# A change to a kernel

A Trainium2 kernel in raw Bass. Each change is traced through the code before it is run; then its result is given, and at the end why.

## The inputs

From the reference program:

~~~python
kernel_name = 'mk_audio_tower_d1_tok_audfeat2048_r4_aa2db9'
~~~

The reference program's inputs, by name, type and shape:

~~~text
x: float32 [64, 750, 1]
L0_tok_W: float32 [512, 128]
L0_tok_b: float32 [512]
L0_attn_Wq: float32 [512, 512]
L0_attn_Wk: float32 [512, 512]
L0_attn_Wv: float32 [512, 512]
L0_attn_Wo: float32 [512, 512]
L0_ffn_w_gate_up: float32 [4096, 512]
L0_ffn_w_down: float32 [512, 2048]
~~~

## The kernel

This version passes the check below. Parts that the changes do not touch are left out, as marked.

~~~python
from contextlib import ExitStack
import concourse.bass as bass
from concourse import mybir
F32 = mybir.dt.float32
F32R = mybir.dt.float32r
ALU = mybir.AluOpType
ACT = mybir.ActivationFunctionType
AX_X = mybir.AxisListType.X
P = 128
B, SEQ = 64, 750
PATCH, STRIDE = 128, 64
NPOS = len(range(0, SEQ - PATCH + 1, STRIDE))
TOK = NPOS * B
NT = TOK // P
D, H, HD = 512, 16, 32
KT = D // P
# ... lines 17 to 19 left out
INTER = 2048
NB = INTER // P
FW = 2 * KT * P + D
BR = 32
EPS = 1e-5
# ... lines 25 to 31 left out
PROJECT = [("k", 0), ("q", 0), ("k", 1), ("q", 1), ("k", 2), ("q", 2), ("v", 0), ("v", 1), ("v", 2),
           ("k", 3), ("q", 3), ("k", 4), ("q", 4), ("v", 3), ("v", 4)]
ROTATE = [item for item in PROJECT if item[0] != "v"]
ROT = 4
NORMS = [(0, t) for t in range(NT)] + [(1, t) for t in (1, 0, 2, 4, 3)]
LN2 = {t: n for n, (ln, t) in enumerate(NORMS) if ln == 1}
UNITS = [(0, 1, (0, 4), (7, 6, 5, 4)), (0, 0, (0, 4), (3, 2, 1, 0)), (0, 2, (0, 2), (9, 8)),
         (1, 2, (2, 4), (9, 8)), (1, 4, (0, 4), (7, 6, 5, 4)), (1, 3, (0, 4), (3, 2, 1, 0))]
VALUES = [(unit[0], i) for unit in UNITS for i in unit[3]]
WO = [1, 0, 2, 4, 3]
POOL_SCORES = [(0, 5), (0, 7), (0, 9), (1, 5), (1, 7)]
POOL_VALUES = [(0, 9), (0, 8), (1, 8), (1, 7), (1, 4)]
SOFTMAX = [(0, 0, (0, 10)), (0, 1, (0, 8)), (0, 1, (8, 10)),
           (1, 0, (0, 10)), (1, 1, (0, 10))]
MASKED = [step for step in SOFTMAX if step[1] == 1]
LN1_BANK = [5, 6]
# ... lines 48 to 54 stand in the diff
UP = (((5, 2 * P), (6, 2 * P)), ((6, 0), (0, 0)))
DOWN = ((0, 1), (2, 3, 4))
SLOTS = 4
# ... lines 58 to 63 stand in the diff
def audio_tower(nc, patches, w_tok, b_tok, w_k, w_q, w_v, w_o, w_ffn, consts, regroup, out):
    ctx = ExitStack()
    with ctx:
        def sb(name, shape, dt=F32, stack=ctx):
            return stack.enter_context(nc.sbuf_tensor(name, shape, dt))
        def sem(name):
            return ctx.enter_context(nc.semaphore(name))
        def f32(ap):
            return ap.bitcast(F32)
        ps = ctx.enter_context(nc.psum_tensor("ps", [P, 8, 512], F32))
        const = sb("const", [P, CONSTS])
        at, cut = 0, {}
        for name, width in CUTS.items():
            cut[name] = const[:, at:at + width]
            at += width
        stage = sb("stage", [P, 4, 2048])
# ... lines 80 to 98 stand in the diff
        wgu = sb("wgu", [P, 2, 2, 2 * KT * P], F32R)
        wd = sb("wd", [P, 2, 2, D], F32R)
        ob = sb("ob", [P, 3, D])
        silu = sb("silu", [P, 2, 3 * P])
        rot_mem = ExitStack()
        rot_cos = sb("rot_cos", [P, 2, D], F32, rot_mem)
        rot_sin = sb("rot_sin", [P, 2, D], F32, rot_mem)
# ... lines 106 to 114 stand in the diff
        pat = sb("pat", [P, 2, TOK], F32R, embed_mem)
        wtok_raw = sb("wtok_raw", [P, D], F32, embed_mem)
        wtok = sb("wtok", [P, 2, D], F32R, embed_mem)
        bias_raw = sb("bias_raw", [2 * BR, D], F32, embed_mem)
        bias_hi = sb("bias_hi", [2 * BR, D], F32R, embed_mem)
# ... lines 120 to 128 left out
        dma_pat, dma_tok, dma_bias, dma_const = sem("dma_pat"), sem("dma_tok"), sem("dma_bias"), sem("dma_const")
        dma_stage = [sem(f"dma_stage{n}") for n in range(4)]
        rot_gone = [sem(f"rot_gone{n}") for n in range(ROT)]
        dma_kq = [sem(f"dma_kq{t}") for t in range(NT)]
        v_gone = [sem(f"v_gone{n}") for n in range(2)]
        dma_v = [sem(f"dma_v{g}") for g in range(NG)]
        dma_out, dma_wo = sem("dma_out"), sem("dma_wo")
# ... lines 136 to 142 stand in the diff
        xnT_mm, xT_hi, xT_lo = sem("xnT_mm"), sem("xT_hi"), sem("xT_lo")
        project_mm, rot_read, rot_sum, v_sb = sem("project_mm"), sem("rot_read"), sem("rot_sum"), sem("v_sb")
        score_pool, score_sum = sem("score_pool"), sem("score_sum")
# ... lines 146 to 155 stand in the diff
        def mm3(pe, dst, lhs, rhs, first, last):
            for n, (a, b) in enumerate(((0, 0), (0, 1), (1, 0))):
                ins = pe.matmul(dst, lhs[a], rhs[b], start=first and n == 0, stop=last and n == 2)
            return ins
        def rotated(eng, g, i):
            for t in ((0, 1, 2), (3, 4, 2))[g][:i // 4 + 1]:
# ... lines 162 to 172 stand in the diff
            if x == 1 and k >= KT - 2:
                eng.wait_ge(wkq_lo[1], KT - 2)
                eng.wait_ge(wq_lo_late, k - (KT - 3))
            else:
                eng.wait_ge(wkq_lo[x], k + 1)
        def key_products(eng, g, i):
            if g:
                eng.wait_ge(pv_mm, VALUES.index((g - 1, i)) + 1)
# ... lines 181 to 187 left out
        def stage_count(p, i, slot):
            before = (slot < SLOTS - 1) + p * NB // SLOTS
            return i * (16 // SLOTS) + (16 * (before + 1) - slot * (16 // SLOTS))
        def store(eng, t, q, buffer):
            g, i = QUADRANTS[t][q]
            eng.dma_start(out[GB * g:GB * (g + 1), i, :], ob[GB * q:GB * (q + 1), buffer, :]).then_inc(dma_out, 16)
        block = ctx.enter_context(nc.Block())
        @block.sync
        def _(sp):
            sp.dma_start(pat_raw[:, :], patches).then_inc(dma_pat, 16)
            sp.dma_start(wtok_raw[:, :], w_tok).then_inc(dma_tok, 16)
            sp.dma_start(bias_raw[:, :], b_tok.broadcast_to([2 * BR, D])).then_inc(dma_bias, 16)
            sp.dma_start(stage[:, 0, :], w_k).then_inc(dma_stage[0], 16)
            sp.dma_start(const[:, :], consts).then_inc(dma_const, 16)
            sp.dma_start(stage[:, 1, :], w_q).then_inc(dma_stage[1], 16)
            sp.dma_start(stage[:, 2, :], w_v).then_inc(dma_stage[2], 16)
            def leave(x, t, buffer, done):
                for q, (g, i) in enumerate(QUADRANTS[t]):
                    sp.dma_start(regroup["kqv".index(x), g, :, :, i, :].rearrange("h b n -> b h n"),
                                 buffer[GB * q:GB * (q + 1)].rearrange("p (h n) -> p h n", h=NQ)).then_inc(done, 16)
            def enter(x, t, g, done):
                dst = {"k": k_all, "q": q_all, "v": v_all}[x]
                own = [i for group, i in QUADRANTS[t] if group == g]
                at = slice(own[0], own[-1] + 1)
                sp.dma_start(dst[:, g, at, :], regroup["kqv".index(x), g].rearrange("h b i n -> (h b) i n")[:, at, :])\
                  .then_inc(done, 16)
            def pair(t):
                items = [ROTATE.index((x, t)) for x in "kq"]
                for n in items:
                    sp.wait_ge(rot_sum, n + 1)
                    leave(ROTATE[n][0], t, rot[:, n % ROT], rot_gone[n % ROT])
                for n in items:
                    sp.wait_ge(rot_gone[n % ROT], 64 * (n // ROT + 1))
                    for g in sorted({g for g, _ in QUADRANTS[t]}):
                        enter(ROTATE[n][0], t, g, dma_kq[t])
            def value_out(t):
                sp.wait_ge(v_sb, t + 1)
                leave("v", t, v_out[:, t % 2], v_gone[t % 2])
            def value_in(t):
                sp.wait_ge(v_gone[t % 2], 64 * (t // 2 + 1))
                for g in sorted({g for g, _ in QUADRANTS[t]}):
                    enter("v", t, g, dma_v[g])
            def block_load(i):
                slot = i % SLOTS
                sp.dma_start(stage[:, slot, 0:FW], w_ffn[i]).then_inc(dma_stage[slot], 16)
            def tile_out(p, u, quarters):
                sp.wait_ge(out_sb[p], u + 1)
# ... lines 235 to 242 left out
            value_out(0)
            value_out(1)
            value_in(0)
            value_in(1)
# ... lines 247 to 278 stand in the diff
                tile_out(Z, u, range(NQ // 2))
            sp.wait_ge(dma_out, 16 * NQ * NT)
        @block.gpsimd
        def _(pool):
            def low(dst, src, hi, done):
                pool.tensor_tensor(dst, src, f32(hi), ALU.subtract).then_inc(done, 1)
            def lo_kq(x, k):
# ... lines 286 to 297 stand in the diff
                pool.wait_ge(rot_read, n + 1)
                if n >= ROT:
                    pool.wait_ge(rot_gone[n % ROT], 64 * (n // ROT))
                pool.tensor_tensor(rot[:, n % ROT], rot_cos[:, n % 2], rot_sin[:, n % 2], ALU.add).then_inc(rot_sum, 1)
            def scores(g, i):
                rotated(pool, g, i)
                key_products(pool, g, i).then_inc(score_pool, 1)
            def values(g, i):
                pool.wait_ge(probs, 1 + [m[0] == g and i in range(*m[2]) for m in MASKED].index(True))
# ... lines 307 to 321 stand in the diff
            lo_kq(0, 0)
            power(1)
            lo_kq(0, 1)
            lo_kq(0, 2)
            power(2)
# ... lines 327 to 335 left out
            rotation_sum(4)
            lo_v(1)
            rotation_sum(5)
            lo_v(2)
            lo_v(3)
# ... lines 341 to 378 stand in the diff
                act.activation(dst, src, ACT.Copy).then_inc(done, 1)
            def embedded(t):
                act.wait_ge(tok_mm, t + 1)
                act.activation(h[:, t], ps[:, t, :], ACT.Copy).then_inc(h_sb, 1)
            def hi_kq(x, k):
                act.wait_ge(dma_stage[x], 16)
                split_hi(wkq[x][:, 0, k], stage[:, x, D * k:D * (k + 1)], wkq_hi[x])
# ... lines 386 to 392 stand in the diff
                split_hi(xT[:, 0, :, P * t:P * (t + 1)],
                         ps[:, ln_bank(n), :].rearrange("p (k n) -> p k n", k=KT), xT_hi)
            def values_out(t):
                n = PROJECT.index(("v", t))
                act.wait_ge(project_mm, n + 1)
                if t >= 2:
                    act.wait_ge(v_gone[t % 2], 64 * (t // 2))
                act.activation(v_out[:, t % 2], ps[:, PROJECT_BANK[n % len(PROJECT_BANK)], :], ACT.Copy).then_inc(v_sb, 1)
            def exponential(n):
                part = slice(*SOFTMAX[n][2])
                act.wait_ge(exp_in, n + 1)
                act.activation(pr[:, part], pr[:, part], ACT.Exp).then_inc(exp_out, 1)
            def hi_attn(u):
                act.wait_ge(pv_mm, VALUES.index((UNITS[u][0], UNITS[u][3][-1])) + 1)
# ... lines 407 to 417 stand in the diff
            split_hi(wtok[:, 0], wtok_raw[:, :], wtok_hi)
            act.wait_ge(dma_bias, 16)
            split_hi(bias_hi[:, :], bias_raw[:, :], bias_high)
            embedded(0)
# ... lines 422 to 438 left out
            hi_xT(4)
            for t in range(NT - 2):
                values_out(t)
            exponential(0)
            exponential(1)
# ... lines 444 to 487 stand in the diff
                first_pass(i)
            hi_attn(3)
            hi_attn(4)
            first_pass(12)
            hi_attn(5)
            hi_xT(LN2[2])
# ... lines 494 to 518 stand in the diff
                    store(act, FIRST[Z] + u, q, u)
        @block.vector
        def _(dve):
            steps = [0]
            def step(ins):
                steps[0] += 1
                ins.then_inc(dve_step, 1)
                dve.wait_ge(dve_step, steps[0])
            def statistics(n):
                ln, t = NORMS[n]
                if ln == 0:
                    dve.wait_ge(h_sb, t + 1)
                else:
                    dve.wait_ge(wo_mm, WO.index(t) + 1)
# ... lines 533 to 544 stand in the diff
                                  ALU.subtract, ALU.mult).then_inc(xn_ready, 1)
# ... lines 546 to 552 stand in the diff
                n, at = ROTATE.index((x, t)), PROJECT.index((x, t))
                dve.wait_ge(project_mm, at + 1)
                if n >= 2:
                    dve.wait_ge(rot_sum, n - 1)
                src = ps[:, PROJECT_BANK[at % len(PROJECT_BANK)], :].rearrange("p (h a d) -> p h a d", h=H, a=2)
# ... lines 558 to 560 left out
                for a in range(2):
                    last = dve.tensor_tensor(by_sin[:, :, a], src[:, :, 1 - a], repeated(sin[:, a], 1, H), ALU.mult)
                last.then_inc(rot_read, 1)
            def scores(g, i):
                if (g, i) in POOL_SCORES:
                    dve.wait_ge(score_pool, POOL_SCORES.index((g, i)) + 1)
# ... lines 567 to 569 left out
                dve.tensor_reduce(sm[:, i, :, 0:i + 1].rearrange("p h j -> p j h"),
                                  products(i).rearrange("p j (h d) -> p j h d", d=HD),
                                  AX_X, ALU.add).then_inc(score_sum, 1)
            def rows(x, part):
                return x[:, slice(*part)].rearrange("p i h j -> p (i h) j")
            def softmax_in(n):
# ... lines 576 to 585 left out
                dve.scalar_tensor_tensor(rows(pr, part), rows(sm, part), -BIG, repeated(flat, 2, NPOS),
                                         ALU.max, ALU.subtract).then_inc(exp_in, 1)
            def softmax_out(n):
# ... lines 589 to 593 left out
                last = dve.tensor_tensor(rows(pr, part), rows(pr, part), repeated(inverse, 2, NPOS), ALU.mult)
                if masked:
                    last.then_inc(probs, 1)
# ... lines 597 to 613 left out
            def values(g, *queries):
                values_arrived(dve, g)
                for i in queries:
                    dve.wait_ge(probs, 1 + [m[0] == g and i in range(*m[2]) for m in MASKED].index(True))
                    value_products(dve, g, i).then_inc(pv_dve, 1)
# ... lines 619 to 621 left out
            dve.tensor_tensor(pat[:, 1], pat_raw[:, :], f32(pat[:, 0]), ALU.subtract).then_inc(pat_lo, 1)
            dve.wait_ge(wtok_hi, 1)
            dve.tensor_tensor(wtok[:, 1], wtok_raw[:, :], f32(wtok[:, 0]), ALU.subtract).then_inc(wtok_lo, 1)
# ... lines 625 to 665 left out
            softmax_in(1)
            softmax_in(2)
            softmax_out(1)
            values(0, 7, 6)
# ... lines 670 to 707 stand in the diff
                    dve.wait_ge(dma_out, 16 * NQ * TILES[A])
# ... lines 709 to 750 stand in the diff
            statistics(LN2[4])
            first_pass(13)
            low(LN2[2])
            normalise(LN2[4])
            statistics(LN2[3])
# ... lines 756 to 765 stand in the diff
            second_pass(1, 1)
            with dve.Fori(0, NB // SLOTS - 1) as n:
                for u in range(SLOTS):
                    second_pass(SLOTS * n + (u + 2), (u + 2) % SLOTS)
            second_pass(NB - 2, 2, next_gu=False)
# ... lines 771 to 774 left out
        def _(pe):
            pe.wait_ge(share_set, 1)
            pe.wait_ge(wtok_hi, 1)
            def embed(t):
# ... lines 779 to 785 left out
                pe.matmul(ps[:, t, :], share[:, :], bias[:, :], start=False, stop=True).then_inc(tok_mm, 1)
            def read_out(stage, n):
                if stage == "embedding":
                    pe.wait_ge(h_sb, n + 1)
                if stage == "projection":
                    x, t = n
                    if x == "v":
                        pe.wait_ge(v_sb, t + 1)
                    else:
                        pe.wait_ge(rot_read, ROTATE.index(n) + 1)
                if stage == "unit":
                    pe.wait_ge(attn_sb, n + 1)
# ... lines 798 to 804 stand in the diff
                    read_out(*last)
                for k in range(KT):
                    ins = pe.transpose(ps[:, ln_bank(n), P * k:P * (k + 1)], xn[:, n % 2, P * k:P * (k + 1)], cut["ident"])
# ... lines 808 to 814 stand in the diff
                elif bank < NT:
                    read_out("embedding", bank)
# ... lines 817 to 823 stand in the diff
                              [w[:, a, k] for a in range(2)], k == 0, k == KT - 1)
                ins.then_inc(project_mm, 1)
            def value_sums(u, last):
                g, t, (a, b), queries = UNITS[u]
                read_out(*last)
                for i in queries:
# ... lines 830 to 836 stand in the diff
                pe.wait_ge(attn_sb, units)
                read_out(*last)
                for k in range(KT):
                    ins = pe.matmul(ps[:, WO_BANK[t], :], attn[:, k, P * t:P * (t + 1)], wo[:, k],
                                    start=k == 0, stop=k == KT - 1)
                ins.then_inc(wo_mm, 1)
# ... lines 843 to 849 left out
            transposes(2, ("norm", 0))
            for n in range(1, 6):
                project(n)
            transposes(3, ("norm", 1))
            transposes(4, ("norm", 2))
# ... lines 855 to 928 stand in the diff
    patches = np.concatenate([xs[GB * g:GB * (g + 1), STRIDE * i:STRIDE * i + PATCH].T
                              for tile in QUADRANTS for g, i in tile], axis=1)
    def k_major(w):
        w = np.asarray(w)
        return w.T.reshape(-1, P, w.shape[0]).transpose(1, 0, 2)
    gate_up = k_major(L0_ffn_w_gate_up).reshape(P, KT, 2, NB, P).transpose(3, 0, 2, 1, 4).reshape(NB, P, 2 * KT * P)
    down = np.asarray(L0_ffn_w_down).T.reshape(NB, P, D)
# ... lines 936 to 966 left out
~~~

## The check

Each version is built for the chip and then run in the instruction-level simulator with its race detector on. The run must end, and the outputs must be finite and agree with the reference within bounds. A version can fail by a data race, a semaphore race, a deadlock, NaN or inf, wrong values, a read of memory that it has not written, or a refusal by the build. The simulator fills memory that was never written with NaN and refuses most reads of bytes that still belong to an earlier tile.

## Change 1, to the kernel above

~~~diff
--- before.py
+++ after.py
@@ -48,7 +48,7 @@
 PROJECT_BANK = [7, 0, 1, 2, 3, 4]
 UNIT_BANK = [5, 6, 2, 3, 4, 2]
 WO_BANK = {1: 0, 0: 1, 2: 7, 4: 3, 3: 7}
-LN2_BANK = {1: 5, 0: 6, 2: 4, 4: 2, 3: 3}
+LN2_BANK = {1: 3, 0: 4, 2: 4, 4: 2, 3: 3}
 A, Z = 0, 1
 FIRST, TILES = (0, 2), (2, 3)
 GATE = (((5, 0), (6, 0)), ((5, 0), (7, 0)))
@@ -58,6 +58,8 @@
 def ln_bank(n):
     ln, t = NORMS[n]
     return LN2_BANK[t] if ln else LN1_BANK[n % 2]
+def split_number(n):
+    return sum(ln == 0 or t in range(FIRST[Z], NT) for ln, t in NORMS[:n + 1])
 def columns(unit):
     _, t, (a, b), _ = UNITS[unit]
     return slice(P * t + GB * a, P * t + GB * b)
@@ -80,19 +82,21 @@
         wo_mem = ExitStack()
         wo = sb("wo", [P, KT, D], F32, wo_mem)
         wo_mem.close()
-        wvo = sb("wvo", [P, 2, KT, D], F32R)
-        attn_mem = ExitStack()
-        attn = sb("attn", [P, KT, TOK], F32, attn_mem)
-        attn_mem.close()
+        wv = sb("wv", [P, 2, KT, D], F32R)
+        whole_mem = ExitStack()
+        whole = sb("whole", [P, 2, KT, TOK], F32, whole_mem)
+        whole_mem.close()
+        attn, xf = whole[:, 0], whole[:, 1, :, 0:2 * P]
         xT = sb("xT", [P, 2, KT, TOK], F32R)
+        gu = sb("gu", [P, 2, 3 * P])
         h = sb("h", [P, NT, D])
         xn = sb("xn", [P, 2, D])
         stats = sb("stats", [P, NT, 6])
         mv = sb("mv", [P, NT, 2])
-        var = sb("var", [P, NT, 1])
+        var, half = sb("var", [P, NT, 1]), sb("half", [P, NT, 1])
         neghalf = sb("neghalf", [P, 1])
         warm = sb("warm", [P, 1])
-        rs0, rs1, rs2, rstd = (sb(n, [P, NT, 1]) for n in ("rs0", "rs1", "rs2", "rstd"))
+        rs0, rs1, rstd = (sb(n, [P, NT, 1]) for n in ("rs0", "rs1", "rstd"))
         qk_mem = ExitStack()
         wkq = [sb(n, [P, 2, KT, D], F32R, qk_mem) for n in ("wk", "wq")]
         qk_mem.close()
@@ -106,9 +110,8 @@
         rot = sb("rot", [P, ROT, D], F32, rot_mem)
         v_out = sb("v_out", [P, 2, D], F32, rot_mem)
         rot_mem.close()
-        gu = sb("gu", [P, 2, 3 * P])
         hT = sb("hT", [P, 2, 2, 3 * P], F32R)
-        sb("fill", [P, (4 + ROT + 2) * D - 6 * P - 12 * P])
+        sb("fill", [P, (4 + ROT + 2) * D - 12 * P])
         k_all, q_all, v_all = (sb(n, [P, NG, NPOS, DH]) for n in ("k_all", "q_all", "v_all"))
         embed_mem = ExitStack()
         pat_raw = sb("pat_raw", [P, TOK], F32, embed_mem)
@@ -136,7 +139,7 @@
         pat_hi, pat_lo, wtok_hi, wtok_lo = sem("pat_hi"), sem("pat_lo"), sem("wtok_hi"), sem("wtok_lo")
         wkq_hi, wkq_lo = [sem("wk_hi"), sem("wq_hi")], [sem("wk_lo"), sem("wq_lo")]
         wq_lo_late = sem("wq_lo_late")
-        wvo_hi, wvo_lo = sem("wvo_hi"), sem("wvo_lo")
+        wv_hi, wv_lo = sem("wv_hi"), sem("wv_lo")
         share_set, neghalf_set = sem("share_set"), sem("neghalf_set")
         bias_high, bias_low = sem("bias_high"), sem("bias_low")
         tok_mm, h_sb, ln_mv, ln_var, ln_pow, xn_ready = (sem(n) for n in ("tok_mm", "h_sb", "ln_mv", "ln_var", "ln_pow", "xn_ready"))
@@ -146,10 +149,10 @@
         exp_in, exp_out = sem("exp_in"), sem("exp_out")
         probs, pv_dve, pv_pool, pv_mm = sem("probs"), sem("pv_dve"), sem("pv_pool"), sem("pv_mm")
         attn_sb, wo_mm = sem("attn_sb"), sem("wo_mm")
-        wgu_hi, wgu_lo, wd_hi, wd_lo, gu_mm, silu_done, gu_prod, hT_hi, hT_lo, down_mm, out_sb = (
-            [sem(f"{n}_{p}") for p in "ab"] for n in
-            ("wgu_hi", "wgu_lo", "wd_hi", "wd_lo", "gu_mm", "silu_done", "gu_prod", "hT_hi", "hT_lo", "down_mm", "out_sb"))
-        dve_step = sem("dve_step")
+        gu_mm, silu_done, gu_prod, down_mm, out_sb = (
+            [sem(f"{n}_{p}") for p in "ab"] for n in ("gu_mm", "silu_done", "gu_prod", "down_mm", "out_sb"))
+        wgu_hi, wgu_lo, wd_hi, wd_lo, hT_hi, hT_lo = (sem(n) for n in ("wgu_hi", "wgu_lo", "wd_hi", "wd_lo", "hT_hi", "hT_lo"))
+        dve_step, xf_sb = sem("dve_step"), sem("xf_sb")
         def repeated(ap, dim, n):
             ap = ap.unsqueeze(dim)
             return ap.broadcast_to([n if d == dim else size for d, size in enumerate(ap.shape)])
@@ -162,11 +165,6 @@
                 eng.wait_ge(dma_kq[t], 16 * 2 * len({group for group, _ in QUADRANTS[t]}))
         def values_arrived(eng, g):
             eng.wait_ge(dma_v[g], 16 * 3)
-        def rotation_done(eng):
-            for buffer in range(ROT):
-                eng.wait_ge(rot_gone[buffer], 64 * len(range(buffer, len(ROTATE), ROT)))
-            for buffer in range(2):
-                eng.wait_ge(v_gone[buffer], 64 * len(range(buffer, NT, 2)))
         def products(i):
             return prod[:, i * (i + 1) // 2:(i + 1) * (i + 2) // 2]
         def kq_split(eng, x, k):
@@ -247,32 +245,25 @@
             value_out(2)
             value_in(2)
             block_load(3)
-            sp.wait_ge(wvo_lo, KT)
+            sp.wait_ge(wv_lo, KT)
             block_load(2)
+            sp.wait_ge(project_mm, len(PROJECT))
+            sp.dma_start(wo[:, :, :].rearrange("p k n -> p (k n)"), w_o).then_inc(dma_wo, 16)
             value_out(3)
             value_in(3)
             value_out(4)
             value_in(4)
-            sp.wait_ge(project_mm, len(PROJECT))
-            sp.dma_start(wo[:, :, :].rearrange("p k n -> p (k n)"), w_o).then_inc(dma_wo, 16)
             pair(3)
             pair(4)
-            with sp.Fori(0, NB // SLOTS - 1) as n:
-                for u in range(SLOTS):
-                    sp.wait_ge(wgu_lo[A], SLOTS * n + (u + 1))
-                    sp.wait_ge(wd_lo[A], SLOTS * n + (u + 1))
-                    sp.dma_start(stage[:, u, 0:FW], w_ffn[bass.ds(SLOTS * n + (SLOTS + u), 1)].rearrange("o p n -> (o p) n"))\
-                      .then_inc(dma_stage[u], 16)
-            for i in range(SLOTS):
-                sp.wait_ge(wgu_lo[A], NB - SLOTS + i + 1)
-                sp.wait_ge(wd_lo[A], NB - SLOTS + i + 1)
-                block_load(i)
+            for i in range(NB):
+                sp.wait_ge(down_mm[A], i + 1 if i < NB - 1 else NB - 1 + TILES[A])
+                block_load((i + SLOTS) % NB)
             for u in range(TILES[A]):
                 tile_out(A, u, range(NQ))
             with sp.Fori(0, NB // SLOTS - 1) as n:
                 for u in range(SLOTS):
-                    sp.wait_ge(wgu_lo[Z], SLOTS * n + (u + 1))
-                    sp.wait_ge(wd_lo[Z], SLOTS * n + (u + 1))
+                    sp.wait_ge(wgu_lo, SLOTS * n + (u + 1))
+                    sp.wait_ge(wd_lo, SLOTS * n + (u + 1))
                     sp.dma_start(stage[:, u, 0:FW], w_ffn[bass.ds(SLOTS * n + (SLOTS + u), 1)].rearrange("o p n -> (o p) n"))\
                       .then_inc(dma_stage[u], 16)
             for u in range(TILES[Z]):
@@ -286,12 +277,10 @@
                 pool.wait_ge(wkq_hi[x], k + 1)
                 low(wkq[x][:, 1, k], stage[:, x, D * k:D * (k + 1)], wkq[x][:, 0, k], wkq_lo[x])
             def lo_v(k):
-                pool.wait_ge(wvo_hi, k + 1)
-                low(wvo[:, 1, k], stage[:, 2, D * k:D * (k + 1)], wvo[:, 0, k], wvo_lo)
+                pool.wait_ge(wv_hi, k + 1)
+                low(wv[:, 1, k], stage[:, 2, D * k:D * (k + 1)], wv[:, 0, k], wv_lo)
             def power(n):
                 t = NORMS[n][1]
-                pool.wait_ge(ln_mv, n + 1)
-                pool.tensor_scalar(var[:, t], mv[:, t, 1:2], EPS, None, ALU.add).then_inc(ln_var, 1)
                 pool.wait_ge(ln_var, n + 1)
                 pool.tensor_tensor(rs0[:, t], var[:, t], neghalf[:, :], ALU.pow).then_inc(ln_pow, 1)
             def rotation_sum(n):
@@ -307,15 +296,9 @@
                 values_arrived(pool, g)
                 pool.wait_ge(score_sum, NPOS * g + i + 1)
                 value_products(pool, g, i).then_inc(pv_pool, 1)
-            def lo_gu(i, slot):
-                pool.wait_ge(wgu_hi[A], i + 1)
-                low(wgu[:, slot % 2, 1], stage[:, slot, 0:2 * KT * P], wgu[:, slot % 2, 0], wgu_lo[A])
-            def lo_down(i, ring, slot, p=A):
-                pool.wait_ge(wd_hi[p], i + 1)
-                low(wd[:, ring, 1], stage[:, slot, 2 * KT * P:FW], wd[:, ring, 0], wd_lo[p])
-            def lo_block(i, slot):
-                lo_gu(i, slot)
-                lo_down(i - 1, (slot + 1) % 2, (slot - 1) % SLOTS)
+            def lo_down(i, ring, slot):
+                pool.wait_ge(wd_hi, i + 1)
+                low(wd[:, ring, 1], stage[:, slot, 2 * KT * P:FW], wd[:, ring, 0], wd_lo)
             pool.memset(neghalf[:, :], -0.5).then_inc(neghalf_set, 1)
             pool.wait_ge(neghalf_set, 1)
             power(0)
@@ -341,38 +324,28 @@
             scores(0, 5)
             scores(0, 7)
             scores(0, 9)
+            pool.wait_ge(pv_dve, len([i for g, i in VALUES if g == 0 and (g, i) not in POOL_VALUES]))
             rotation_sum(6)
+            rotation_sum(7)
+            power(LN2[1])
+            pool.wait_ge(xn_ready, LN2[1] + 1)
             values(0, 9)
-            rotation_sum(7)
+            power(LN2[0])
+            pool.wait_ge(xn_ready, LN2[0] + 1)
             rotation_sum(8)
+            rotation_sum(9)
             values(0, 8)
-            rotation_sum(9)
-            lo_gu(0, 0)
-            power(LN2[1])
-            power(LN2[0])
-            lo_gu(1, 1)
-            lo_down(0, 0, 0)
             scores(1, 5)
             scores(1, 7)
-            lo_block(2, 2)
-            lo_block(3, 3)
-            with pool.Fori(0, 2) as n:
-                for u in range(SLOTS):
-                    lo_block(SLOTS * n + (SLOTS + u), u)
             values(1, 8)
             values(1, 7)
             values(1, 4)
-            lo_block(12, 0)
-            lo_block(13, 1)
             power(LN2[2])
             power(LN2[4])
-            lo_block(14, 2)
             power(LN2[3])
-            lo_block(15, 3)
-            lo_down(15, 1, 3)
             with pool.Fori(0, NB // SLOTS) as n:
                 for u in range(SLOTS):
-                    lo_down(SLOTS * n + u, u % 2, u, p=Z)
+                    lo_down(SLOTS * n + u, u % 2, u)
         @block.scalar
         def _(act):
             def split_hi(dst, src, done):
@@ -386,7 +359,7 @@
             def hi_v():
                 act.wait_ge(dma_stage[2], 16)
                 for k in range(KT):
-                    split_hi(wvo[:, 0, k], stage[:, 2, D * k:D * (k + 1)], wvo_hi)
+                    split_hi(wv[:, 0, k], stage[:, 2, D * k:D * (k + 1)], wv_hi)
             def hi_xT(n):
                 t = NORMS[n][1]
                 act.wait_ge(xnT_mm, n + 1)
@@ -407,11 +380,14 @@
                 a, b = UNITS[u][2]
                 split_hi(attn[:, :, columns(u)],
                          ps[:, UNIT_BANK[u], :].rearrange("p (k n) -> p k n", k=KT)[:, :, GB * a:GB * b], attn_sb)
-            def hi_gu(p, i, ring, slot):
-                act.wait_ge(dma_stage[slot], stage_count(p, i, slot))
-                split_hi(wgu[:, ring, 0], stage[:, slot, 0:2 * KT * P], wgu_hi[p])
-            def hi_down(p, i, ring, slot):
-                split_hi(wd[:, ring, 0], stage[:, slot, 2 * KT * P:FW], wd_hi[p])
+            def whole_tokens(t):
+                act.wait_ge(xnT_mm, LN2[t] + 1)
+                split_hi(xf[:, :, P * t:P * (t + 1)], ps[:, LN2_BANK[t], :].rearrange("p (k n) -> p k n", k=KT), xf_sb)
+            def hi_gu(i, ring, slot):
+                act.wait_ge(dma_stage[slot], stage_count(Z, i, slot))
+                split_hi(wgu[:, ring, 0], stage[:, slot, 0:2 * KT * P], wgu_hi)
+            def hi_down(i, ring, slot):
+                split_hi(wd[:, ring, 0], stage[:, slot, 2 * KT * P:FW], wd_hi)
             act.wait_ge(dma_pat, 16)
             split_hi(pat[:, 0], pat_raw[:, :], pat_hi)
             act.wait_ge(dma_tok, 16)
@@ -444,44 +420,41 @@
             exponential(2)
             for t in range(NT - 2, NT):
                 values_out(t)
-            act.wait_ge(project_mm, len(PROJECT))
-            hi_gu(A, 0, 0, 0)
-            hi_down(A, 0, 0, 0)
-            hi_gu(A, 1, 1, 1)
             act.wait_ge(neghalf_set, 1)
             act.activation(warm[:, :], neghalf[:, :], ACT.Silu)
             hi_attn(0)
             hi_attn(1)
-            hi_attn(2)
-            hi_xT(LN2[1])
-            hi_xT(LN2[0])
-            def ffn_step(p, i, u, first=False, next_gu=True, next_down=True):
-                ring = u % 2
-                cols = slice(0, P * TILES[p])
+            whole_tokens(1)
+            whole_tokens(0)
+            def silu_gate(p, i, ring):
                 (gate, at) = GATE[p][ring]
                 act.wait_ge(gu_mm[p], 2 * i + (2 if p == A else 1))
-                act.activation(silu[:, ring, cols], ps[:, gate, at:at + P * TILES[p]], ACT.Silu).then_inc(silu_done[p], 1)
+                act.activation(silu[:, ring, 0:P * TILES[p]], ps[:, gate, at:at + P * TILES[p]], ACT.Silu).then_inc(silu_done[p], 1)
+            def first_pass(i):
+                silu_gate(A, i, i % 2)
+            def second_pass(i, u, first=False, next_gu=True, next_down=True):
+                ring = u % 2
+                silu_gate(Z, i, ring)
                 if next_gu:
-                    act.wait_ge(gu_mm[p], 2 * i + 2)
-                    act.wait_ge(wgu_lo[p], i + 1)
-                    hi_gu(p, i + 2, ring, (u + 2) % SLOTS)
-                act.wait_ge(gu_prod[p], i + 1)
+                    act.wait_ge(gu_mm[Z], 2 * i + 2)
+                    act.wait_ge(wgu_lo, i + 1)
+                    hi_gu(i + 2, ring, (u + 2) % SLOTS)
+                act.wait_ge(gu_prod[Z], i + 1)
                 if not first:
-                    act.wait_ge(down_mm[p], i - 1)
-                split_hi(hT[:, ring, 0, cols], gu[:, ring, cols], hT_hi[p])
+                    act.wait_ge(down_mm[Z], i - 1)
+                split_hi(hT[:, ring, 0], gu[:, ring], hT_hi)
                 if next_down:
                     if not (isinstance(i, int) and i < 1):
-                        act.wait_ge(down_mm[p], i)
-                        act.wait_ge(wd_lo[p], i)
-                    hi_down(p, i + 1, 1 - ring, (u + 1) % SLOTS)
-            def first_pass(i):
-                ffn_step(A, i, i % SLOTS, first=i < 2,
-                         next_gu=i < NB - 2, next_down=i < NB - 1)
-            rotation_done(act)
-            for i in range(6):
+                        act.wait_ge(down_mm[Z], i)
+                        act.wait_ge(wd_lo, i)
+                    hi_down(i + 1, 1 - ring, (u + 1) % SLOTS)
+            for i in range(4):
+                first_pass(i)
+            hi_attn(2)
+            for i in range(4, 7):
                 first_pass(i)
             exponential(3)
-            for i in range(6, 9):
+            for i in range(7, 9):
                 first_pass(i)
             exponential(4)
             for i in range(9, 12):
@@ -494,25 +467,19 @@
             first_pass(13)
             hi_xT(LN2[4])
             first_pass(14)
-            act.wait_ge(gu_mm[A], 2 * NB - 2)
-            act.wait_ge(wgu_lo[A], NB - 1)
-            hi_gu(Z, 0, 0, 0)
+            hi_gu(0, 0, 0)
             hi_xT(LN2[3])
             first_pass(15)
-            act.wait_ge(down_mm[A], NB - 1)
-            act.wait_ge(wd_lo[A], NB - 1)
-            hi_down(Z, 0, 0, 0)
-            act.wait_ge(gu_mm[A], 2 * NB)
-            act.wait_ge(wgu_lo[A], NB)
-            hi_gu(Z, 1, 1, 1)
+            hi_down(0, 0, 0)
+            hi_gu(1, 1, 1)
             act.wait_ge(down_mm[A], NB - 1 + TILES[A])
-            ffn_step(Z, 0, 0, first=True)
-            ffn_step(Z, 1, 1, first=True)
+            second_pass(0, 0, first=True)
+            second_pass(1, 1, first=True)
             with act.Fori(0, NB // SLOTS - 1) as n:
                 for u in range(SLOTS):
-                    ffn_step(Z, SLOTS * n + (u + 2), (u + 2) % SLOTS)
-            ffn_step(Z, NB - 2, 2, next_gu=False)
-            ffn_step(Z, NB - 1, 3, next_gu=False, next_down=False)
+                    second_pass(SLOTS * n + (u + 2), (u + 2) % SLOTS)
+            second_pass(NB - 2, 2, next_gu=False)
+            second_pass(NB - 1, 3, next_gu=False, next_down=False)
             for u in range(TILES[Z]):
                 act.wait_ge(out_sb[Z], u + 1)
                 for q in range(NQ // 2, NQ):
@@ -533,12 +500,15 @@
                     step(dve.tensor_tensor(h[:, t], ps[:, WO_BANK[t], :], h[:, t], ALU.add))
                 step(dve.bn_stats(stats[:, t], h[:, t]))
                 dve.bn_aggr(mv[:, t], stats[:, t]).then_inc(ln_mv, 1)
+                dve.wait_ge(ln_mv, n + 1)
+                dve.tensor_scalar(var[:, t], mv[:, t, 1:2], EPS, None, ALU.add).then_inc(ln_var, 1)
+                dve.wait_ge(ln_var, n + 1)
+                step(dve.tensor_scalar(half[:, t], var[:, t], -0.5, None, ALU.mult))
             def normalise(n):
                 t = NORMS[n][1]
                 dve.wait_ge(ln_pow, n + 1)
-                step(dve.tensor_scalar(rs1[:, t], var[:, t], rs0[:, t], rs0[:, t], ALU.mult, ALU.mult))
-                step(dve.tensor_scalar(rs2[:, t], rs1[:, t], -0.5, 1.5, ALU.mult, ALU.add))
-                step(dve.tensor_tensor(rstd[:, t], rs0[:, t], rs2[:, t], ALU.mult))
+                step(dve.tensor_scalar(rs1[:, t], half[:, t], rs0[:, t], rs0[:, t], ALU.mult, ALU.mult))
+                step(dve.tensor_scalar(rstd[:, t], rs1[:, t], 1.5, rs0[:, t], ALU.add, ALU.mult))
                 if n >= 2:
                     dve.wait_ge(xnT_mm, n - 1)
                 dve.tensor_scalar(xn[:, n % 2], h[:, t], mv[:, t, 0:1], rstd[:, t],
@@ -546,7 +516,7 @@
             def low(n):
                 t = NORMS[n][1]
                 cols = slice(P * t, P * (t + 1))
-                dve.wait_ge(xT_hi, n + 1)
+                dve.wait_ge(xT_hi, split_number(n))
                 dve.tensor_tensor(xT[:, 1, :, cols], ps[:, ln_bank(n), :].rearrange("p (k n) -> p k n", k=KT),
                                   f32(xT[:, 0, :, cols]), ALU.subtract).then_inc(xT_lo, 1)
             def rotate(x, t):
@@ -670,38 +640,34 @@
             softmax_out(2)
             values(0, 5, 4, 3, 2, 1, 0)
             rotate("q", 3)
+            statistics(LN2[1])
+            normalise(LN2[1])
             rotate("k", 4)
+            statistics(LN2[0])
+            normalise(LN2[0])
             rotate("q", 4)
-            statistics(LN2[1])
-            statistics(LN2[0])
-            normalise(LN2[1])
-            normalise(LN2[0])
-            low(LN2[1])
-            low(LN2[0])
-            def lo_gu(p, i, ring, slot):
-                dve.wait_ge(wgu_hi[p], i + 1)
+            def lo_gu(i, ring, slot):
+                dve.wait_ge(wgu_hi, i + 1)
                 dve.tensor_tensor(wgu[:, ring, 1], stage[:, slot, 0:2 * KT * P], f32(wgu[:, ring, 0]), ALU.subtract)\
-                   .then_inc(wgu_lo[p], 1)
+                   .then_inc(wgu_lo, 1)
             def up_product(p, i, ring):
                 cols = slice(0, P * TILES[p])
                 (up, at) = UP[p][ring]
+                if p == A and i >= 2:
+                    dve.wait_ge(down_mm[A], i - 1)
                 dve.wait_ge(gu_mm[p], 2 * i + 2)
                 dve.wait_ge(silu_done[p], i + 1)
                 dve.tensor_tensor(gu[:, ring, cols], silu[:, ring, cols], ps[:, up, at:at + P * TILES[p]], ALU.mult)\
                    .then_inc(gu_prod[p], 1)
-            def low_product(p, i, ring):
-                cols = slice(0, P * TILES[p])
-                dve.wait_ge(hT_hi[p], i + 1)
-                dve.tensor_tensor(hT[:, ring, 1, cols], gu[:, ring, cols], f32(hT[:, ring, 0, cols]),
-                                  ALU.subtract).then_inc(hT_lo[p], 1)
             def first_pass(i):
                 up_product(A, i, i % 2)
-                low_product(A, i, i % 2)
             def second_pass(i, u, next_gu=True):
-                up_product(Z, i, u % 2)
-                low_product(Z, i, u % 2)
+                ring = u % 2
+                up_product(Z, i, ring)
+                dve.wait_ge(hT_hi, i + 1)
+                dve.tensor_tensor(hT[:, ring, 1], gu[:, ring], f32(hT[:, ring, 0]), ALU.subtract).then_inc(hT_lo, 1)
                 if next_gu:
-                    lo_gu(Z, i + 2, u % 2, (u + 2) % SLOTS)
+                    lo_gu(i + 2, ring, (u + 2) % SLOTS)
             def tile_sum(p, u):
                 dve.wait_ge(down_mm[p], NB + u)
                 if p == Z and u < TILES[A]:
@@ -709,42 +675,32 @@
                 dve.tensor_tensor(ob[:, u], ps[:, DOWN[p][u], :], h[:, FIRST[p] + u], ALU.add).then_inc(out_sb[p], 1)
             for i in range(4):
                 scores(1, i)
-            rotation_done(dve)
-            up_product(A, 0, 0)
+            first_pass(0)
+            first_pass(1)
             scores(1, 4)
-            low_product(A, 0, 0)
-            up_product(A, 1, 1)
+            first_pass(2)
             scores(1, 5)
-            low_product(A, 1, 1)
             scores(1, 6)
-            up_product(A, 2, 0)
+            first_pass(3)
             scores(1, 7)
-            low_product(A, 2, 0)
             scores(1, 8)
-            first_pass(3)
+            first_pass(4)
             scores(1, 9)
-            first_pass(4)
+            first_pass(5)
             softmax_in(3)
-            first_pass(5)
-            up_product(A, 6, 0)
+            first_pass(6)
             softmax_out(3)
-            low_product(A, 6, 0)
             heavy_keys()
             first_pass(7)
             softmax_in(4)
             first_pass(8)
-            up_product(A, 9, 1)
             softmax_out(4)
-            low_product(A, 9, 1)
-            values(1, 9)
-            up_product(A, 10, 0)
-            values(1, 6)
-            low_product(A, 10, 0)
+            first_pass(9)
+            values(1, 9, 6)
+            first_pass(10)
             values(1, 5, 3)
-            up_product(A, 11, 1)
-            values(1, 2, 1)
-            low_product(A, 11, 1)
-            values(1, 0)
+            first_pass(11)
+            values(1, 2, 1, 0)
             first_pass(12)
             statistics(LN2[2])
             normalise(LN2[2])
@@ -756,10 +712,10 @@
             first_pass(14)
             low(LN2[4])
             normalise(LN2[3])
-            lo_gu(Z, 0, 0, 0)
+            lo_gu(0, 0, 0)
             low(LN2[3])
             first_pass(15)
-            lo_gu(Z, 1, 1, 1)
+            lo_gu(1, 1, 1)
             for u in range(TILES[A]):
                 tile_sum(A, u)
             second_pass(0, 0)
@@ -798,7 +754,7 @@
                 if stage == "wo":
                     pe.wait_ge(ln_mv, LN2[n] + 1)
                 if stage == "norm":
-                    pe.wait_ge(xT_lo, n + 1)
+                    pe.wait_ge(xT_lo, split_number(n))
             def transposes(n, last):
                 pe.wait_ge(xn_ready, n + 1)
                 if last:
@@ -808,7 +764,7 @@
                 ins.then_inc(xnT_mm, 1)
             def project(n):
                 x, t = PROJECT[n]
-                w = wvo if x == "v" else wkq["kq".index(x)]
+                w = wv if x == "v" else wkq["kq".index(x)]
                 bank = PROJECT_BANK[n % len(PROJECT_BANK)]
                 if n >= len(PROJECT_BANK):
                     read_out("projection", PROJECT[n - len(PROJECT_BANK)])
@@ -817,7 +773,7 @@
                 pe.wait_ge(xT_lo, t + 1)
                 for k in range(KT):
                     if x == "v":
-                        pe.wait_ge(wvo_lo, k + 1)
+                        pe.wait_ge(wv_lo, k + 1)
                     else:
                         kq_split(pe, "kq".index(x), k)
                     ins = mm3(pe, ps[:, bank, :], [xT[:, a, k, P * t:P * (t + 1)] for a in range(2)],
@@ -830,7 +786,7 @@
                     pe.wait_ge(pv_pool if (g, i) in POOL_VALUES else pv_dve, value_number((g, i)))
                     dst = ps[:, UNIT_BANK[u], :].rearrange("p (k q b) -> p k q b", k=KT, q=NQ)[:, :, QUADRANTS[t].index((g, i))]
                     for j in range(i + 1):
-                        ins = pe.matmul(dst, products(i)[:, j], cut["ident"], start=j == 0, stop=j == i)
+                        ins = pe.matmul(dst, products(i)[:, j], cut["ident"], start=j == 0, stop=j == i, is_transpose=True)
                     ins.then_inc(pv_mm, 1)
             def project_out(t, units, last):
                 pe.wait_ge(dma_wo, 16)
@@ -855,74 +811,98 @@
             for n in range(6, len(PROJECT)):
                 project(n)
             value_sums(0, ("norm", 4))
+            project_out(1, 1, ("projection", ("v", 3)))
             value_sums(1, ("norm", 3))
-            project_out(1, 1, ("projection", ("v", 3)))
             project_out(0, 2, ("projection", ("v", 4)))
-            value_sums(2, ("projection", ("k", 3)))
-            transposes(LN2[1], ("unit", 0))
-            transposes(LN2[0], ("unit", 1))
-            def gate_up(p, i, ring):
-                pe.wait_ge(wgu_lo[p], i + 1)
-                at = P * FIRST[p]
-                for up, (bank, col) in enumerate((GATE[p][ring], UP[p][ring])):
-                    if p == Z and up and isinstance(i, int) and i == 1:
+            def gate_up_whole(i, *tiles):
+                slot, ring = i % SLOTS, i % 2
+                pe.wait_ge(dma_stage[slot], stage_count(A, i, slot))
+                a, b = P * tiles[0], P * tiles[-1] + P
+                for bank, at in (GATE[A][ring], UP[A][ring]):
+                    for k in range(KT):
+                        w = D * (at > 0) + P * k
+                        ins = pe.matmul(ps[:, bank, at + a:at + b], stage[:, slot, w:w + P], xf[:, k, a:b],
+                                        start=k == 0, stop=k == KT - 1)
+                    if 0 in tiles:
+                        ins.then_inc(gu_mm[A], 1)
+            def down_whole(i):
+                pe.wait_ge(gu_prod[A], i + 1)
+                last = i == NB - 1
+                for u in range(TILES[A]):
+                    ins = pe.matmul(ps[:, DOWN[A][u], :], gu[:, i % 2, P * u:P * (u + 1)], stage[:, i % SLOTS, 2 * KT * P:FW],
+                                    start=i == 0, stop=last)
+                    if last:
+                        ins.then_inc(down_mm[A], 1)
+                if not last:
+                    ins.then_inc(down_mm[A], 1)
+            def first_pass(i):
+                pe.wait_ge(gu_prod[A], i - 1)
+                gate_up_whole(i, 0, 1)
+                down_whole(i - 1)
+            def gate_up(i, ring):
+                pe.wait_ge(wgu_lo, i + 1)
+                for up, (bank, col) in enumerate((GATE[Z][ring], UP[Z][ring])):
+                    if up and isinstance(i, int) and i == 1:
                         pe.wait_ge(out_sb[A], 1)
                     for k in range(KT):
                         w = D * up + P * k
-                        ins = mm3(pe, ps[:, bank, col:col + P * TILES[p]], [wgu[:, ring, a, w:w + P] for a in range(2)],
-                                  [xT[:, a, k, at:at + P * TILES[p]] for a in range(2)], k == 0, k == KT - 1)
-                    ins.then_inc(gu_mm[p], 1)
-            def down(p, i, ring, first=False, last=False):
-                pe.wait_ge(hT_lo[p], i + 1)
-                pe.wait_ge(wd_lo[p], i + 1)
-                for u in range(TILES[p]):
-                    ins = mm3(pe, ps[:, DOWN[p][u], :], [hT[:, ring, a, P * u:P * (u + 1)] for a in range(2)],
+                        ins = mm3(pe, ps[:, bank, col:col + P * TILES[Z]], [wgu[:, ring, a, w:w + P] for a in range(2)],
+                                  [xT[:, a, k, P * FIRST[Z]:TOK] for a in range(2)], k == 0, k == KT - 1)
+                    ins.then_inc(gu_mm[Z], 1)
+            def down(i, ring, first=False, last=False):
+                pe.wait_ge(hT_lo, i + 1)
+                pe.wait_ge(wd_lo, i + 1)
+                for u in range(TILES[Z]):
+                    ins = mm3(pe, ps[:, DOWN[Z][u], :], [hT[:, ring, a, P * u:P * (u + 1)] for a in range(2)],
                               [wd[:, ring, a] for a in range(2)], first, last)
                     if last:
-                        ins.then_inc(down_mm[p], 1)
+                        ins.then_inc(down_mm[Z], 1)
                 if not last:
-                    ins.then_inc(down_mm[p], 1)
-            def first_pass(i, ring):
-                pe.wait_ge(gu_prod[A], i - 1)
-                gate_up(A, i, ring)
-                down(A, i - 1, 1 - ring)
-            read_out("norm", LN2[0])
-            gate_up(A, 0, 0)
-            gate_up(A, 1, 1)
+                    ins.then_inc(down_mm[Z], 1)
+            transposes(LN2[1], ("projection", ("q", 3)))
+            pe.wait_ge(xf_sb, 1)
+            gate_up_whole(0, 1)
+            gate_up_whole(1, 1)
+            transposes(LN2[0], ("projection", ("k", 4)))
+            pe.wait_ge(xf_sb, 2)
+            gate_up_whole(0, 0)
+            gate_up_whole(1, 0)
             read_out("wo", 0)
-            down(A, 0, 0, first=True)
-            with pe.Fori(0, 5) as n:
-                first_pass(2 * n + 2, 0)
-                first_pass(2 * n + 3, 1)
+            down_whole(0)
+            first_pass(2)
+            first_pass(3)
+            value_sums(2, ("projection", ("k", 3)))
+            for i in range(4, 12):
+                first_pass(i)
             value_sums(3, ("projection", ("q", 3)))
             value_sums(4, ("projection", ("k", 4)))
             project_out(2, 4, ("projection", ("q", 4)))
-            first_pass(12, 0)
+            first_pass(12)
             value_sums(5, ("unit", 2))
             project_out(4, 5, ("unit", 3))
             transposes(LN2[2], ("unit", 4))
-            first_pass(13, 1)
+            first_pass(13)
             project_out(3, 6, ("wo", 2))
             transposes(LN2[4], ("unit", 5))
-            first_pass(14, 0)
+            first_pass(14)
             pe.wait_ge(gu_prod[A], NB - 2)
-            gate_up(A, NB - 1, 1)
+            gate_up_whole(NB - 1, 0, 1)
             transposes(LN2[3], ("wo", 4))
-            down(A, NB - 2, 0)
+            down_whole(NB - 2)
             read_out("norm", LN2[3])
             pe.wait_ge(gu_prod[A], NB)
-            gate_up(Z, 0, 0)
-            down(A, NB - 1, 1, last=True)
-            gate_up(Z, 1, 1)
-            down(Z, 0, 0, first=True)
+            gate_up(0, 0)
+            down_whole(NB - 1)
+            gate_up(1, 1)
+            down(0, 0, first=True)
             with pe.Fori(0, NB // 2 - 1) as n:
                 pe.wait_ge(gu_prod[Z], 2 * n + 1)
-                gate_up(Z, 2 * n + 2, 0)
-                down(Z, 2 * n + 1, 1)
+                gate_up(2 * n + 2, 0)
+                down(2 * n + 1, 1)
                 pe.wait_ge(gu_prod[Z], 2 * n + 2)
-                gate_up(Z, 2 * n + 3, 1)
-                down(Z, 2 * n + 2, 0)
-            down(Z, NB - 1, 1, last=True)
+                gate_up(2 * n + 3, 1)
+                down(2 * n + 2, 0)
+            down(NB - 1, 1, last=True)
 def lay_out(x, L0_tok_W, L0_tok_b, L0_attn_Wq, L0_attn_Wk, L0_attn_Wv, L0_attn_Wo, L0_ffn_w_gate_up, L0_ffn_w_down):
     import numpy as np
     xs = np.asarray(x)[:, :, 0]
~~~

### Trace

1. The diff in order:
- LN2 tiles 1 and 0 move to banks 3 and 4; `split_number` is added.
- `wvo` becomes `wv`. `whole` holds `attn` and `xf` over `xT`. `gu` leaves the `rot` overlay, `half` replaces `rs2`, and `fill` is resized.
- The FFN semaphores are split or made single, `xf_sb` is added, and `rotation_done` is removed.
- sync: the `wo` load comes earlier, and pass A reloads on `down_mm[A]`.
- gpsimd: `var` and pass A low parts go, and the order changes.
- scalar: `whole_tokens` is added, and pass A runs only Silu.
- vector: `var` and `half`, a shorter Newton step, a moved pass A.
- tensor: `is_transpose=True` on value sums, fp32 `gate_up_whole` and `down_whole`, a new order.

2. Overlays. `NPOS`=10, `TOK`=640, `NT`=5. `whole` and `xT` both hold 2·4·640 floats. `xf` is `xT[:,1]`, columns 0 to 255. Does its write meet a projection read? `whole_tokens(1)` waits `xnT_mm` 6, incremented on PE after all 15 projections; the skill page on TensorE states that matmuls complete in program order. Later `low` writes start at column 256. `hi_attn(0)` waits `pv_mm` 4, also after the projections. `wo` covers `wv[:,0]`, and its load waits `project_mm` 15. These close.

3. `rot_mem` is 10·512 = 5120 floats; `hT` takes 1536 and `fill` the other 3584, so the layout after it holds. `gu` adds 3 KiB. Does removing `rotation_done` expose `hT`? It covers `rot_cos` and half of `rot_sin`, last read by `rotation_sum(9)`. That feeds `pair(4)`, `dma_kq`, group 1 scores and then the second pass, so `hT` is written much later. `silu` lies over the end of `wkq` at most, and its first write waits `gu_mm[A]` 2, after the projections. Closed.

4. Normalisation. `bn_aggr` increments `ln_mv`, which is waited before `var`; `ln_var` is waited before `half` and by gpsimd's power. The value is `(-0.5*var*rs0*rs0 + 1.5) * rs0`, the same Newton step. A pointer scalar beside an fp32 immediate is legal. Each step waits on `dve_step`, so no same-engine stale read remains.

5. `split_number` gives 1..5 for n=0..4, then 5, 5, 6, 7, 8. `xT_hi` and `xT_lo` each get five LN1 increments and three for tiles 2, 4, 3. The waits at n=7, 8, 9 are 6, 7, 8. They match.

6. PSUM banks. q3 is projection 10, bank 3; k4 is 11, bank 4. The LN2 transposes wait `rot_read` 8 and 9 for exactly these. Units 3 and 4 reuse banks 3 and 4 after PE waited `xf_sb` 1 and 2. Banks 5 and 6, held by units 0 and 1, are free because `project_out(0, 2, ...)` waited `attn_sb` 2. v3 is in bank 0 and v4 in bank 1, matching the two output projections. `down_whole(0)` takes banks 0 and 1 after `ln_mv` 7. No conflict.

7. Pass A gate/up. Block 0 tile 1 is computed without an increment, then tile 0 adds two to `gu_mm[A]`; block 1 brings it to 4. Does `start` on tile 0 damage tile 1 in bank 5? The PSUM skill page says it clears bits over the bank, not data, and tile 1's groups are finished. Block 2 waits `gu_prod` 1 before bank 5 is rewritten; block 15 waits 14. Vector waits `silu_done`, so the two readers of a bank do not collide. `w = D * (at > 0) + P * k` picks gate at 0 and up at 512.

8. Pass A down. Blocks 0..14 add one each, block 15 adds two: 17, the value the scalar engine and sync wait for. `gu` ring reuse at i=2 waits `down_mm` 1, at 8 waits 7, at 15 waits 14: block i-2 has been read. Second-pass `gu` writes follow tile sums waiting 16 and 17.

9. Stage slots. PE waits `stage_count(A,0,0)`=32 and `(A,3,3)`=16, i.e. projection weight plus block 0, and block 3 alone. Sync reloads slot 0 at `down_mm` 1, slot 3 at 4, and for i=12 loads block 0 at 13. Pass Z waits 96 on slot 0: 1+4+1 loads; 80 on slot 3: 4+1. The loads of blocks 0 and 1 stand in omitted lines. Second-pass low counts start from zero, and the first 12 of their 16 blocks match sync's waits.

10. Can the new order lock? `wo` waits for 15 projections; the last needs v2 read out, which does not need v3 or v4 sent. Gpsimd waits `pv_dve` 8, and vector forms 8 non-pool group 0 products first. `rotation_sum(6)` and `(7)` need k3 and q3 rotated, before `statistics(LN2[1])`. k4 then needs `rot_sum` 7; q4 needs 8. Power for tile 1 precedes the `xn_ready` 6 wait, power for tile 0 the wait for 7.

11. Vector's `scores(1, 8)` waits `pv_mm` 10, which comes from `value_sums(2)`, after PE block 3. PE there needs `gu_prod` 3, given before `scores(1, 5)`. Vector's own block 3 needs only `gu_mm` 8, issued before `value_sums(2)`. Scalar places `hi_attn(2)` after Silu 3. Gpsimd finishes both group 0 values before `scores(1,5)`. No cycle appears. At the tail, `hi_gu(0)` needs `down_mm` 13 and `hi_gu(1)` needs 14, both passed by PE block 14.

12. Second-pass banks. `gate_up(0,0)` writes 5 and 6 after `gu_prod[A]` 16; `gate_up(1,1)` writes 7, and 0 after `out_sb[A]` 1; down writes 2, 3, 4 after `xT_lo` 8. All readers are finished.

13. Do the new transpose-mode matmuls still accumulate? `start=j == 0` and later j without it. The operands and destination are fp32. The PSUM page says that 1- and 2-byte transposes never add, and that an fp32 transpose sets the written bits. It does not state the fp32 addition outright, but limits the exception to narrow elements. Each destination is 4·32=128 columns, equal to the identity's width. Nothing printed makes this a plain overwrite, though it stays the least certain point.

14. Fp32 `stage`, `xf` and `gu` are legal PE operands, and the 256-column output fits half a bank. The riskiest new access is reading `xf` over old `xT` bytes, closed by `xnT_mm` in `whole_tokens` and by `pe.wait_ge(xf_sb, ...)`. The main remaining risk is fp32 transpose accumulation, then unseen space. The forecast is a pass.

Verdict before the run: it passes the check (chance of passing: 80 in 100).

### Result

The version passed the check. It also gave the right result on a Trainium2 chip.

## Why change 1 passed

A near version failed with a data race:

~~~text
RaceCondition: Single-core race (core 0)
WRITE(stage) without proper synchronization with prior op READ(stage) which is PE instruction #570, but this WRITE is only synchronized with PE instructions through #569. The current op is SDMA packets on HWDGE queue of SP (qSPDynamicHW) engines 0,1,2,3,4,5,6,7,8,9,10,11,12,13,14,15 (#105 on engine 0).
Prior Instruction I-2150 :  PE Matmult out=[dt.float32@ps_set+512:[[4096, 128], [1, 512]]] in=[dt.float32@stage_set+7168:[[8192, 128], [1, 512]], dt.float32@gu_set+512:[[768, 128], [1, 128]]] start_tensor_calc=False stop_tensor_calc=True tile_size=(128, 128) tile_position=(0, 0)  update:S[down_mm_a]++1
[cut]
~~~

From that version to this one:

~~~diff
--- before.py
+++ after.py
@@ -257,5 +257,5 @@
             pair(4)
             for i in range(NB):
-                sp.wait_ge(down_mm[A], i + 1)
+                sp.wait_ge(down_mm[A], i + 1 if i < NB - 1 else NB - 1 + TILES[A])
                 block_load((i + SLOTS) % NB)
             for u in range(TILES[A]):
~~~

The rule comes from the code. `down_whole(i)` adds one to `down_mm[A]` for each of blocks 0 to 14, and that increment sits on tile 1's matmul. For block 15 it adds one on each tile, so 16 means that tile 0 is done and 17 that tile 1 is done.

Both tiles read the down weights of block 15 in `stage` slot 3. At i=15 sync issues `block_load((i + SLOTS) % NB)`, which is block 3 into slot 3. The passing line waits for `NB - 1 + TILES[A]` = 17.

The near version waits for 16. Its message fits: PE #570 reads `stage_set+7168`, which is 3·2048 + 1024, the down weights of slot 3. It reads `gu_set+512`, tile 1 in ring 1, and writes `ps_set+512`, bank 1. The DMA was synchronised only through #569, the tile 0 matmul that brings the count to 16. For i from 0 to 14 both versions wait for i + 1, where the increment already stands on the last reader.

The TensorE page says that matmuls complete in order, so 17 covers both. The near version on a chip was not run; nothing orders its write after that read.

The trace in hindsight. Step 8 decided it: "block 15 adds two: 17, the value the scalar engine and sync wait for". The recount gives 15 + 2 = 17. It did not tie the second increment to slot 3, the place where the near version broke. Step 9 gave slot 3's first reload on `down_mm[A]`, at 4, but not its last on that count, at 17.

One sentence of step 11 says too little. Vector's block 3 does not need "only" `gu_mm` 8: `up_product` also waits for `down_mm[A]` 2 and `silu_done[A]` 4. PE gives the first in its block 2, and the scalar engine gives the second before `hi_attn(2)`, so the finding of no cycle stands. 

The pass with a right chip result settles step 13's doubt about accumulating fp32 transposes in this kernel, and step 14's about space, which had not been summed. Step 9 rested partly on left-out lines for the loads of blocks 0 and 1.

To carry over. When a DMA's reuse of a buffer waits on a matmul count, find which matmul carries each increment. If the last block counts once per tile, check that the wait before its reload reaches the last tile's increment.
